# A change to a kernel

A Trainium2 kernel in Tile. Each change is traced through the code before it is run; then its result is given, and at the end why.

## The inputs

From the reference program:

~~~python
kernel_name = 'mk_adj_resnorm_d2_adj_512_2eb7de'
def setup_inputs(seed: int = 0):
    np.random.seed(seed)
    _w = jnp.asarray
    def _rec_inputs():
        import jax
        import jax.numpy as jnp
        _gk = jax.random.key(seed)
        x = -0.000929 + 1 * jax.random.normal(jax.random.fold_in(_gk, 1), (32, 512, 512), jnp.float32)
        _a = jax.random.bernoulli(jax.random.fold_in(_gk, 2), 0.03125, (512, 512))
        adj = _a.astype(jnp.int32)
        return x, adj
    x, adj = _rec_inputs()
    def _L0_gnn_setup():
        import jax, jax.numpy as jnp
        import numpy as np
        B, K, DIN, DOUT = (32, 64, 512, 512)
        key = jax.random.key(seed)
        k1, k2, k3, k4 = jax.random.split(key, 4)
        x = jax.random.normal(k1, (B, K, DIN), dtype=jnp.float32)
        adj = jax.random.randint(k2, (K, K), 0, 2, dtype=jnp.int32)
        W = jax.random.normal(k3, (DOUT, 2 * DIN), dtype=jnp.float32) * 0.02
        b = jax.random.normal(k4, (DOUT,), dtype=jnp.float32) * 0.02
        return {'x': x, 'adj': adj, 'W': W, 'b': b}
    _L0_gnn_all = _L0_gnn_setup()
    _L0_gnn_in = {k: v for k, v in _L0_gnn_all.items() if k in ('W', 'b', )}
    del _L0_gnn_all
    def _L1_gnn_setup():
        import jax, jax.numpy as jnp
        import numpy as np
        D_MODEL = 512
        NUM_HEADS = 8
        D_HEAD = D_MODEL // NUM_HEADS
        B, N = (4, 2048)
        key = jax.random.key(seed)
        ks = jax.random.split(key, 10)
        s = 1.0 / np.sqrt(D_MODEL)
        inp = {'h': jax.random.normal(ks[0], (B, N, D_MODEL), dtype=jnp.float32), 'adj': jax.random.randint(ks[1], (N, N), 0, 2, dtype=jnp.int32), 'Wq': jax.random.uniform(ks[2], (D_MODEL, D_MODEL), jnp.float32, -s, s), 'bq': jax.random.uniform(ks[3], (D_MODEL,), jnp.float32, -s, s), 'Wk': jax.random.uniform(ks[4], (D_MODEL, D_MODEL), jnp.float32, -s, s), 'bk': jax.random.uniform(ks[5], (D_MODEL,), jnp.float32, -s, s), 'Wv': jax.random.uniform(ks[6], (D_MODEL, D_MODEL), jnp.float32, -s, s), 'bv': jax.random.uniform(ks[7], (D_MODEL,), jnp.float32, -s, s), 'Wo': jax.random.uniform(ks[8], (D_MODEL, D_MODEL), jnp.float32, -s, s), 'bo': jax.random.uniform(ks[9], (D_MODEL,), jnp.float32, -s, s)}
        return inp
    _L1_gnn_all = _L1_gnn_setup()
    _L1_gnn_in = {k: v for k, v in _L1_gnn_all.items() if k in ('Wq', 'bq', 'Wk', 'bk', 'Wv', 'bv', 'Wo', 'bo', )}
    del _L1_gnn_all
    return {
        "x": x,
        "adj": adj,
        "L0_gnn_W": _L0_gnn_in["W"],
        "L0_gnn_b": _L0_gnn_in["b"],
        "L1_gnn_Wq": _L1_gnn_in["Wq"],
        "L1_gnn_bq": _L1_gnn_in["bq"],
        "L1_gnn_Wk": _L1_gnn_in["Wk"],
        "L1_gnn_bk": _L1_gnn_in["bk"],
        "L1_gnn_Wv": _L1_gnn_in["Wv"],
        "L1_gnn_bv": _L1_gnn_in["bv"],
        "L1_gnn_Wo": _L1_gnn_in["Wo"],
        "L1_gnn_bo": _L1_gnn_in["bo"],
    }
~~~

## The kernel

This version passes the check below.

~~~python
from contextlib import ExitStack
from types import SimpleNamespace
import concourse.bass as bass
import concourse.tile as tile
from concourse import mybir
from concourse.masks import make_identity
from concourse._compat import with_exitstack
FT = mybir.dt.float32
BF = mybir.dt.bfloat16
I32 = mybir.dt.int32
AF = mybir.ActivationFunctionType
OP = mybir.AluOpType
AX = mybir.AxisListType
P = 128
H = 8
EPS = 1e-5
BIG = 1e30
SAFE = 1e18
@with_exitstack
def gnn_attention_kernel(
    ctx: ExitStack,
    tc: tile.TileContext,
    x: bass.AP,
    adj: bass.AP,
    wiT: bass.AP,
    wjT: bass.AP,
    b0: bass.AP,
    wqT: bass.AP,
    bq: bass.AP,
    wkT: bass.AP,
    bk: bass.AP,
    wvT: bass.AP,
    bv: bass.AP,
    woT: bass.AP,
    bo: bass.AP,
    out: bass.AP,
):
    nc = tc.nc
    B, N, D = x.shape
    NC = N // P
    DC = D // P
    HP = H // 2
    HD = D // H
    QSCALE = HD ** -0.5
    assert N == 512 and D == 512 and HD == 64
    const = ctx.enter_context(tc.tile_pool(name="const", bufs=1))
    psum = ctx.enter_context(tc.tile_pool(name="psum", bufs=2, space=bass.MemoryType.PSUM))
    ctx.enter_context(tc.manual_schedule())
    fast = ctx.enter_context(ExitStack())
    pools = SimpleNamespace(work=fast.enter_context(tc.tile_pool(name="work", bufs=2)))
    def work(shape, name, bufs, dtype=FT):
        return pools.work.tile(shape, dtype, name=name, bufs=bufs)
    def mm_tile():
        return psum.tile([P, 512], FT, name="mm", bufs=2)
    def ov_tile():
        return psum.tile([P, 512], FT, name="ov", bufs=2)
    def sc_tile():
        return psum.tile([P, 2, N], FT, name="sc", bufs=2)
    XT, XD, AX_T, HT, MV = {}, {}, {}, {}, {}
    QT, KT, V, OT = {}, {}, {}, {}
    def rows(ap):
        return ap.rearrange("(c p) d -> p c d", p=P)
    def load_x(b):
        XT[b] = work([P, NC, D], "xh", 3)
        nc.sync.dma_start(XT[b], rows(x[b]))
    adj_i = work([P, NC, N], "l0", 3, I32)
    nc.sync.dma_start(adj_i, rows(adj))
    load_x(0)
    def load_w(name, src, eng):
        t = const.tile([P, DC, D], FT, name=name)
        eng.dma_start(t, rows(src))
        return t
    def load_row(name, src):
        t = const.tile([P, D], FT, name=name)
        nc.gpsimd.dma_start(t, bass.AP(tensor=src.tensor, offset=src.offset, ap=[[0, P], [1, D]]))
        return t
    def load_col(name, src):
        t = const.tile([P, DC], FT, name=name)
        nc.gpsimd.dma_start(t, src)
        return t
    wj = load_w("wj", wjT, nc.scalar)
    wi = load_w("wi", wiT, nc.scalar)
    ident = const.tile([P, P], FT, name="ident")
    make_identity(nc, ident)
    ones = const.tile([P, P], FT, name="ones")
    nc.gpsimd.memset(ones, 1.0)
    mhalf = const.tile([P, 1], FT, name="mhalf")
    nc.gpsimd.memset(mhalf, -0.5)
    b0_r = load_row("b0_r", b0)
    bv_r = load_row("bv_r", bv)
    bo_r = load_row("bo_r", bo)
    bq_c = load_col("bq_c", bq)
    bk_c = load_col("bk_c", bk)
    nc.gpsimd.tensor_scalar(bq_c, bq_c, QSCALE, 1.0, op0=OP.mult, op1=OP.mult)
    wv = load_w("wv", wvT, nc.sync)
    wq = load_w("wq", wqT, nc.sync)
    wk = load_w("wk", wkT, nc.scalar)
    wo = load_w("wo", woT, nc.scalar)
    load_x(1)
    adj_f = work([P, NC, N], "l0", 3)
    nc.vector.tensor_copy(adj_f, adj_i)
    adjT = const.tile([P, NC, N], FT, name="adjT")
    for jc in range(NC):
        pt = mm_tile()
        for ic in range(NC):
            nc.tensor.transpose(pt[:, ic * P:(ic + 1) * P], adj_f[:, ic, jc * P:(jc + 1) * P], ident)
        nc.scalar.copy(adjT[:, jc, :], pt)
    deg_c = const.tile([P, NC], FT, name="deg_c")
    nc.vector.reduce_sum(deg_c, adj_f, axis=AX.X)
    deg_r = const.tile([P, N], FT, name="deg_r")
    pd = mm_tile()
    for jc in range(NC):
        nc.tensor.matmul(pd, ones, adjT[:, jc, :], start=(jc == 0), stop=(jc == NC - 1))
    nc.scalar.copy(deg_r, pd)
    edge = const.tile([P, NC, N], BF, name="edge")
    nc.vector.tensor_scalar(edge, adjT, 0.0, None, op0=OP.not_equal)
    told = const.tile([P, B * HP], FT, name="told")
    def ln_stats(mv, y):
        st = work([P, 6], "st", 4)
        nc.vector.bn_stats(st, y)
        nc.vector.bn_aggr(mv[:, 0:2], st)
        nc.gpsimd.tensor_scalar(mv[:, 2:3], mv[:, 1:2], EPS, 1.0, op0=OP.add, op1=OP.mult)
        nc.gpsimd.tensor_tensor(mv[:, 3:4], mv[:, 2:3], mhalf, OP.pow)
    def ln_apply(mv, y):
        nc.vector.tensor_scalar(y, y, mv[:, 0:1], mv[:, 3:4], op0=OP.subtract, op1=OP.mult)
    def l0_gather(b, dc):
        xt = XT[b]
        if dc == 0:
            XD[b] = work([P, DC, N], "l0", 3)
            AX_T[b] = work([P, DC, N], "l0", 3)
        pt = mm_tile()
        for jc in range(NC):
            nc.tensor.transpose(pt[:, jc * P:(jc + 1) * P], xt[:, jc, dc * P:(dc + 1) * P], ident)
        nc.vector.tensor_mul(XD[b][:, dc, :], pt, deg_r)
        pm = mm_tile()
        for jc in range(NC):
            nc.tensor.matmul(pm, xt[:, jc, dc * P:(dc + 1) * P], adjT[:, jc, :],
                             start=(jc == 0), stop=(jc == NC - 1))
        nc.scalar.copy(AX_T[b][:, dc, :], pm)
    def l0_out(b, ic):
        y = XT[b][:, ic, :]
        nc.vector.scalar_tensor_tensor(y, b0_r, deg_c[:, ic:ic + 1], y, op0=OP.mult, op1=OP.add)
        pm = mm_tile()
        for w, src in ((0, XD[b]), (1, AX_T[b])):
            for dc in range(DC):
                nc.tensor.matmul(pm, src[:, dc, ic * P:(ic + 1) * P], (wi, wj)[w][:, dc, :],
                                 start=(w == 0 and dc == 0), stop=(w == 1 and dc == DC - 1))
        if ic > 0:
            ln_apply(MV[ic - 1], XT[b][:, ic - 1, :])
        nc.vector.tensor_add(y, y, pm)
        MV[ic] = work([P, 4], "mv", 8)
        ln_stats(MV[ic], y)
        if ic == NC - 1:
            ln_apply(MV[ic], y)
    def l0_norm(b, ic):
        y = XT[b][:, ic, :]
        if ic == 0:
            HT[b] = work([P, DC, N], "l0", 3)
        pt = mm_tile()
        for dc in range(DC):
            nc.tensor.transpose(pt[:, dc * P:(dc + 1) * P], y[:, dc * P:(dc + 1) * P], ident)
        nc.scalar.copy(HT[b][:, :, ic * P:(ic + 1) * P], pt.rearrange("p (c i) -> p c i", c=DC))
        nc.gpsimd.tensor_add(y, y, bo_r)
    def v_out(b, ic):
        if ic == 0:
            V[b] = work([P, NC, D], "v", 2)
        pm = mm_tile()
        for dc in range(DC):
            nc.tensor.matmul(pm, HT[b][:, dc, ic * P:(ic + 1) * P], wv[:, dc, :],
                             start=(dc == 0), stop=(dc == DC - 1))
        nc.vector.tensor_add(V[b][:, ic, :], pm, bv_r)
    def q_out(b, hp):
        QT[b, hp] = work([P, N], "q", 6)
        pm = mm_tile()
        for dc in range(DC):
            nc.tensor.matmul(pm, wq[:, dc, hp * P:(hp + 1) * P], HT[b][:, dc, :],
                             start=(dc == 0), stop=(dc == DC - 1))
        nc.scalar.activation(QT[b, hp], pm, AF.Identity, bias=bq_c[:, hp:hp + 1], scale=QSCALE)
    def k_out(b, hp):
        KT[b, hp] = work([P, N], "k", 6)
        pm = mm_tile()
        for dc in range(DC):
            nc.tensor.matmul(pm, wk[:, dc, hp * P:(hp + 1) * P], HT[b][:, dc, :],
                             start=(dc == 0), stop=(dc == DC - 1))
        nc.scalar.activation(KT[b, hp], pm, AF.Identity, bias=bk_c[:, hp:hp + 1], scale=1.0)
    E, ES, PV, RL = {}, {}, {}, {}
    def scores(b, hp, kc):
        ps = sc_tile()
        for s in range(2):
            r = slice(s * HD, (s + 1) * HD)
            nc.tensor.matmul(ps[:, s, :], KT[b, hp][r, kc * P:(kc + 1) * P], QT[b, hp][r, :],
                             start=True, stop=True)
        e = E[kc] = work([P, 2, N], "e", 5)
        nc.scalar.activation(e, ps, AF.Exp)
        nc.vector.tensor_tensor(e, e, edge[:, kc:kc + 1, :].to_broadcast([P, 2, N]), op=OP.mult)
        if kc == 1:
            ES[hp] = work([P, 2, N], "es", 2)
            nc.vector.tensor_add(ES[hp], E[0], E[1])
        elif kc > 1:
            nc.vector.tensor_add(ES[hp], ES[hp], e)
    def values(b, hp, half):
        if half == 0:
            PV[hp] = ov_tile()
        for kc in range(2 * half, 2 * half + 2):
            for s in range(2):
                c0 = hp * P + s * HD
                nc.tensor.matmul(PV[hp][s * HD:(s + 1) * HD, :], V[b][:, kc, c0:c0 + HD], E[kc][:, s, :],
                                 start=(kc == 0), stop=(kc == NC - 1))
    def sums(b, hp):
        pl = ov_tile()
        for s in range(2):
            nc.tensor.matmul(pl[s * HD:(s + 1) * HD, :], ones[:, :HD], ES[hp][:, s, :], start=True, stop=True)
        RL[hp] = (pl, work([P, N], "rl", 2))
    def invert(b, hp, part):
        pl, rl = RL[hp]
        c = slice(part * N // 2, (part + 1) * N // 2)
        nc.vector.reciprocal(rl[:, c], pl[:, c])
    def scale(b, hp):
        pl, rl = RL[hp]
        j = b * HP + hp
        t = work([P, N], "junk", 1)
        nc.vector.tensor_tensor_reduce(t, pl, rl, 1.0, 0.0, OP.add, OP.add, told[:, j:j + 1])
        OT[b, hp] = work([P, N], "oT", 6)
        nc.vector.tensor_mul(OT[b, hp], PV[hp], rl)
    def proj(b, ic):
        y = XT[b][:, ic, :]
        pm = mm_tile()
        for hp in range(HP):
            nc.tensor.matmul(pm, OT[b, hp][:, ic * P:(ic + 1) * P], wo[:, hp, :],
                             start=(hp == 0), stop=(hp == HP - 1))
        nc.vector.tensor_add(y, y, pm)
        MV[b, ic] = work([P, 4], "mv", 8)
        ln_stats(MV[b, ic], y)
    def store(b):
        for ic in range(NC):
            ln_apply(MV.pop((b, ic)), XT[b][:, ic, :])
        nc.sync.dma_start(rows(out[b]), XT.pop(b))
    MM, TR, PAIR = 0.86, 0.13, 0.9
    def first(b):
        f = [(4 * (MM + TR), l0_gather, b, dc) for dc in range(DC)]
        return f
    def second(b):
        out_ = [(8 * MM, l0_out, b, ic) for ic in range(NC)]
        norm = [(4 * TR, l0_norm, b, ic) for ic in range(NC)]
        v = [(4 * MM, v_out, b, ic) for ic in range(NC)]
        q = [(4 * MM, q_out, b, hp) for hp in range(HP)]
        k = [(4 * MM, k_out, b, hp) for hp in range(HP)]
        return [out_[0], out_[1], norm[0], out_[2], norm[1], out_[3], norm[2], v[0], v[1], norm[3],
                v[2], v[3], q[0], k[0], q[1], k[1], q[2], k[2], q[3], k[3]]
    def last(b):
        return [(4 * MM, proj, b, ic) for ic in range(NC)] + [(0.0, store, b)]
    def run(f):
        f[1](*f[2:])
    for f in first(0) + second(0):
        run(f)
    STEPS = 2 * HP
    for b in range(B + 1):
        todo = first(b + 1) if b + 1 < B else []
        if b > 0:
            todo = todo + last(b - 1)
        if b + 1 < B:
            todo = todo + second(b + 1)
        total, done, at = sum(f[0] for f in todo), 0.0, 0
        extra = []
        for step in range(STEPS):
            if b < B:
                hp, half = divmod(step, 2)
                scores(b, hp, 2 * half)
                scores(b, hp, 2 * half + 1)
                if step > 0:
                    ph, phalf = divmod(step - 1, 2)
                    values(b, ph, phalf)
                    if phalf == 1:
                        sums(b, ph)
                        extra = [(invert, b, ph, 0), (invert, b, ph, 1), (scale, b, ph)]
            if step == 0 and b > 0:
                values(b - 1, HP - 1, 1)
                sums(b - 1, HP - 1)
                extra = [(invert, b - 1, HP - 1, 0), (invert, b - 1, HP - 1, 1), (scale, b - 1, HP - 1)]
            if step == 5 and b + 2 < B:
                load_x(b + 2)
            while at < len(todo) and done < total * (step + 1) / STEPS - 1e-6:
                while extra and todo[at][1] is proj:
                    g = extra.pop(0)
                    g[0](*g[1:])
                run(todo[at])
                done += todo[at][0]
                at += 1
                if extra:
                    g = extra.pop(0)
                    g[0](*g[1:])
            for g in extra:
                g[0](*g[1:])
            extra = []
        for f in todo[at:]:
            run(f)
    tot = const.tile([P, 1], FT, name="tot")
    nc.vector.reduce_sum(tot, told, axis=AX.X)
    pd = mm_tile()
    nc.tensor.matmul(pd[:, 0:1], ones, tot, start=True, stop=True)
    nc.vector.tensor_scalar(tot, pd[:, 0:1], SAFE, None, op0=OP.is_lt)
    again = const.tile([P, 1], I32, name="again")
    nc.vector.tensor_scalar(again, tot, -1.0, 1.0, op0=OP.mult, op1=OP.add)
    fast.close()
    flag = nc.values_load(again[0:1, 0:1], min_val=0, max_val=1)
    with tc.If(flag > 0), tc.tile_pool(name="general", bufs=1) as pools.work:
        adj_i = work([P, NC, N], "l0", 3, I32)
        nc.sync.dma_start(adj_i, rows(adj))
        bias_m = work([P, NC, N], "bias_m", 1)
        nc.vector.tensor_scalar(bias_m, adj_i, 0.0, -BIG, op0=OP.is_equal, op1=OP.mult)
        any_c = work([P, NC], "any_c", 1)
        nan_c = work([P, NC], "nan_c", 1)
        nc.vector.reduce_max(any_c, bias_m, axis=AX.X)
        nc.vector.tensor_scalar(any_c, any_c, 0.0, None, op0=OP.is_equal)
        nc.vector.reciprocal(nan_c, any_c)
        nc.vector.tensor_scalar(nan_c, nan_c, 0.0, None, op0=OP.mult)
        with tc.For_i(0, B, 1) as b:
            g = "general"
            XT[g] = work([P, NC, D], "xh", 1)
            nc.sync.dma_start(XT[g], x[bass.ds(b, 1)].rearrange("o (c p) d -> p (o c) d", p=P))
            for f in first(g) + second(g):
                run(f)
            for hp in range(HP):
                OT[g, hp] = work([P, N], "oT", HP)
                for qb in range(NC):
                    ps = sc_tile()
                    pr = work([P, 2, N], "pr", 2)
                    sm = work([P, 8], "sm", 2)
                    pT = work([P, 2, NC, P], "pT", 2)
                    for s in range(2):
                        r = slice(s * HD, (s + 1) * HD)
                        nc.tensor.matmul(ps[:, s, :], QT[g, hp][r, qb * P:(qb + 1) * P], KT[g, hp][r, :],
                                         start=True, stop=True)
                    for s in range(2):
                        nc.vector.tensor_tensor_reduce(pr[:, s, :], ps[:, s, :], bias_m[:, qb, :], 1.0, -3.0e38,
                                                       OP.add, OP.max, sm[:, s:s + 1])
                    nc.vector.tensor_scalar(sm[:, 2:4], sm[:, 0:2], -1.0, nan_c[:, qb:qb + 1],
                                            op0=OP.mult, op1=OP.add)
                    for s in range(2):
                        nc.scalar.activation(pr[:, s, :], pr[:, s, :], AF.Exp, bias=sm[:, 2 + s:3 + s], scale=1.0,
                                             accum_out=sm[:, 4 + s:5 + s])
                    nc.vector.reciprocal(sm[:, 6:8], sm[:, 4:6])
                    for s in range(2):
                        nc.vector.tensor_scalar(pr[:, s, :], pr[:, s, :], sm[:, 6 + s:7 + s], None, op0=OP.mult)
                        pt = mm_tile()
                        for kc in range(NC):
                            nc.tensor.transpose(pt[:, kc * P:(kc + 1) * P], pr[:, s, kc * P:(kc + 1) * P], ident)
                        nc.vector.tensor_copy(pT[:, s].rearrange("p c i -> p (c i)"), pt)
                    pm = ov_tile()
                    for kc in range(NC):
                        for s in range(2):
                            c0 = hp * P + s * HD
                            nc.tensor.matmul(pm[s * HD:(s + 1) * HD, :P], V[g][:, kc, c0:c0 + HD], pT[:, s, kc, :],
                                             start=(kc == 0), stop=(kc == NC - 1))
                    nc.scalar.copy(OT[g, hp][:, qb * P:(qb + 1) * P], pm[:, :P])
            for ic in range(NC):
                proj(g, ic)
            for ic in range(NC):
                ln_apply(MV.pop((g, ic)), XT[g][:, ic, :])
            nc.sync.dma_start(out[bass.ds(b, 1)].rearrange("o (c p) d -> p (o c) d", p=P), XT.pop(g))
def kernel(**inputs):
    import numpy as _np
    import concourse.bacc as _bacc
    import concourse.tile as _tile
    from concourse import mybir as _mybir
    from concourse.bass_utils import run_bass_kernel_spmd as _run
    a = {k: _np.asarray(v) for k, v in inputs.items()}
    D = a["x"].shape[-1]
    W = a["L0_gnn_W"]
    laid = {
        "x": a["x"],
        "adj": a["adj"],
        "wiT": W[:, :D].T,
        "wjT": W[:, D:].T,
        "b0": a["L0_gnn_b"],
        "wqT": a["L1_gnn_Wq"].T,
        "bq": a["L1_gnn_bq"].reshape(-1, 128).T,
        "wkT": a["L1_gnn_Wk"].T,
        "bk": a["L1_gnn_bk"].reshape(-1, 128).T,
        "wvT": a["L1_gnn_Wv"].T,
        "bv": a["L1_gnn_bv"],
        "woT": a["L1_gnn_Wo"].T,
        "bo": a["L1_gnn_bo"],
    }
    nc = _bacc.Bacc("TRN2", target_bir_lowering=False, num_devices=1)
    arrays, args = {}, []
    for name, v in laid.items():
        v = _np.ascontiguousarray(v)
        arrays[f"in_{name}_dram"] = v
        args.append(nc.dram_tensor(f"in_{name}_dram", v.shape, _mybir.dt.from_np(v.dtype), kind="ExternalInput").ap())
    args.append(nc.dram_tensor("out_0_dram", a["x"].shape, _mybir.dt.float32, kind="ExternalOutput").ap())
    with _tile.TileContext(nc) as tc:
        gnn_attention_kernel(tc, *args)
    r = _run(nc, [arrays], core_ids=[0])
    return r.results[0]["out_0_dram"]
~~~

## The check

Each version is built for the chip and then run in the instruction-level simulator with its race detector on. The run must end, and the outputs must be finite and agree with the reference within bounds. A version can fail by a data race, a semaphore race, a deadlock, NaN or inf, wrong values, a read of memory that it has not written, or a refusal by the build. The simulator fills memory that was never written with NaN and refuses most reads of bytes that still belong to an earlier tile. Tile gives a tile its slot at its first write; tiles of one tag take their slots in the order in which the code first writes them, while other ready work may be reordered; a deadlock over slots is found when the kernel is built.

## Change 1, to the kernel above

~~~diff
--- before.py
+++ after.py
@@ -6,6 +6,7 @@
 from concourse.masks import make_identity
 from concourse._compat import with_exitstack
 FT = mybir.dt.float32
+FR = mybir.dt.float32r
 BF = mybir.dt.bfloat16
 I32 = mybir.dt.int32
 AF = mybir.ActivationFunctionType
@@ -99,12 +100,15 @@
     load_x(1)
     adj_f = work([P, NC, N], "l0", 3)
     nc.vector.tensor_copy(adj_f, adj_i)
-    adjT = const.tile([P, NC, N], FT, name="adjT")
-    for jc in range(NC):
-        pt = mm_tile()
-        for ic in range(NC):
-            nc.tensor.transpose(pt[:, ic * P:(ic + 1) * P], adj_f[:, ic, jc * P:(jc + 1) * P], ident)
-        nc.scalar.copy(adjT[:, jc, :], pt)
+    def turned(adj_f):
+        t = work([P, NC, N], "l0", 3)
+        for jc in range(NC):
+            pt = mm_tile()
+            for ic in range(NC):
+                nc.tensor.transpose(pt[:, ic * P:(ic + 1) * P], adj_f[:, ic, jc * P:(jc + 1) * P], ident)
+            nc.scalar.copy(t[:, jc, :], pt)
+        return t
+    adjT = turned(adj_f)
     deg_c = const.tile([P, NC], FT, name="deg_c")
     nc.vector.reduce_sum(deg_c, adj_f, axis=AX.X)
     deg_r = const.tile([P, N], FT, name="deg_r")
@@ -114,7 +118,12 @@
     nc.scalar.copy(deg_r, pd)
     edge = const.tile([P, NC, N], BF, name="edge")
     nc.vector.tensor_scalar(edge, adjT, 0.0, None, op0=OP.not_equal)
-    told = const.tile([P, B * HP], FT, name="told")
+    told = const.tile([P, B * HP + 1], FT, name="told")
+    adjR = const.tile([P, NC, N], FR, name="adjR")
+    nc.scalar.copy(adjR, adjT)
+    nc.vector.tensor_tensor(adj_f, adjT, adjR.bitcast(FT), op=OP.not_equal)
+    nc.vector.reduce_sum(told[:, B * HP:], adj_f.rearrange("p c i -> p (c i)"), axis=AX.X)
+    nc.vector.tensor_scalar(told[:, B * HP:], told[:, B * HP:], 2.0 * SAFE, None, op0=OP.mult)
     def ln_stats(mv, y):
         st = work([P, 6], "st", 4)
         nc.vector.bn_stats(st, y)
@@ -123,7 +132,15 @@
         nc.gpsimd.tensor_tensor(mv[:, 3:4], mv[:, 2:3], mhalf, OP.pow)
     def ln_apply(mv, y):
         nc.vector.tensor_scalar(y, y, mv[:, 0:1], mv[:, 3:4], op0=OP.subtract, op1=OP.mult)
-    def l0_gather(b, dc):
+    SPLIT = {}
+    def split(b, dc):
+        xs = XT[b][:, :, dc * P:(dc + 1) * P]
+        hi = work([P, NC, P], "xhi", 2, FR)
+        lo = work([P, NC, P], "xlo", 2, FR)
+        nc.scalar.copy(hi, xs)
+        nc.vector.tensor_sub(lo, xs, hi.bitcast(FT))
+        SPLIT[b, dc] = (hi, lo)
+    def l0_gather(b, dc, adjT=None):
         xt = XT[b]
         if dc == 0:
             XD[b] = work([P, DC, N], "l0", 3)
@@ -133,9 +150,20 @@
             nc.tensor.transpose(pt[:, jc * P:(jc + 1) * P], xt[:, jc, dc * P:(dc + 1) * P], ident)
         nc.vector.tensor_mul(XD[b][:, dc, :], pt, deg_r)
         pm = mm_tile()
-        for jc in range(NC):
-            nc.tensor.matmul(pm, xt[:, jc, dc * P:(dc + 1) * P], adjT[:, jc, :],
-                             start=(jc == 0), stop=(jc == NC - 1))
+        if adjT is None:
+            if dc == 0:
+                split(b, 0)
+            if dc + 1 < DC:
+                split(b, dc + 1)
+            parts = SPLIT.pop((b, dc))
+            for w in range(2):
+                for jc in range(NC):
+                    nc.tensor.matmul(pm, parts[w][:, jc, :], adjR[:, jc, :],
+                                     start=(w == 0 and jc == 0), stop=(w == 1 and jc == NC - 1))
+        else:
+            for jc in range(NC):
+                nc.tensor.matmul(pm, xt[:, jc, dc * P:(dc + 1) * P], adjT[:, jc, :],
+                                 start=(jc == 0), stop=(jc == NC - 1))
         nc.scalar.copy(AX_T[b][:, dc, :], pm)
     def l0_out(b, ic):
         y = XT[b][:, ic, :]
@@ -190,7 +218,7 @@
             r = slice(s * HD, (s + 1) * HD)
             nc.tensor.matmul(ps[:, s, :], KT[b, hp][r, kc * P:(kc + 1) * P], QT[b, hp][r, :],
                              start=True, stop=True)
-        e = E[kc] = work([P, 2, N], "e", 5)
+        e = E[kc] = work([P, 2, N], "e", 4)
         nc.scalar.activation(e, ps, AF.Exp)
         nc.vector.tensor_tensor(e, e, edge[:, kc:kc + 1, :].to_broadcast([P, 2, N]), op=OP.mult)
         if kc == 1:
@@ -220,7 +248,7 @@
         j = b * HP + hp
         t = work([P, N], "junk", 1)
         nc.vector.tensor_tensor_reduce(t, pl, rl, 1.0, 0.0, OP.add, OP.add, told[:, j:j + 1])
-        OT[b, hp] = work([P, N], "oT", 6)
+        OT[b, hp] = work([P, N], "oT", 5)
         nc.vector.tensor_mul(OT[b, hp], PV[hp], rl)
     def proj(b, ic):
         y = XT[b][:, ic, :]
@@ -236,9 +264,8 @@
             ln_apply(MV.pop((b, ic)), XT[b][:, ic, :])
         nc.sync.dma_start(rows(out[b]), XT.pop(b))
     MM, TR, PAIR = 0.86, 0.13, 0.9
-    def first(b):
-        f = [(4 * (MM + TR), l0_gather, b, dc) for dc in range(DC)]
-        return f
+    def first(b, *graph):
+        return [(4 * (MM + TR), l0_gather, b, dc, *graph) for dc in range(DC)]
     def second(b):
         out_ = [(8 * MM, l0_out, b, ic) for ic in range(NC)]
         norm = [(4 * TR, l0_norm, b, ic) for ic in range(NC)]
@@ -306,6 +333,10 @@
     with tc.If(flag > 0), tc.tile_pool(name="general", bufs=1) as pools.work:
         adj_i = work([P, NC, N], "l0", 3, I32)
         nc.sync.dma_start(adj_i, rows(adj))
+        adj_f = work([P, NC, N], "l0", 3)
+        nc.vector.tensor_copy(adj_f, adj_i)
+        adj_t = work([P, NC, N], "adj_t", 1)
+        nc.vector.tensor_copy(adj_t, turned(adj_f))
         bias_m = work([P, NC, N], "bias_m", 1)
         nc.vector.tensor_scalar(bias_m, adj_i, 0.0, -BIG, op0=OP.is_equal, op1=OP.mult)
         any_c = work([P, NC], "any_c", 1)
@@ -318,7 +349,7 @@
             g = "general"
             XT[g] = work([P, NC, D], "xh", 1)
             nc.sync.dma_start(XT[g], x[bass.ds(b, 1)].rearrange("o (c p) d -> p (o c) d", p=P))
-            for f in first(g) + second(g):
+            for f in first(g, adj_t) + second(g):
                 run(f)
             for hp in range(HP):
                 OT[g, hp] = work([P, N], "oT", HP)
~~~

### Trace

1. The hunks, in order.
 - `FR` names float32r.
 - adjT moves from `const` into a work tile, tag "l0" (3 slots of 8 KiB), filled by `turned`.
 - `told` grows to 129 columns. `adjR` (const, FR, 8 KiB) is new, with a comparison written into `adj_f`, a sum into `told[:, 128:]` and a scaling.
 - `split` adds tags "xhi" and "xlo", 2 slots of 2 KiB each, FR.
 - `l0_gather` gets a parameter `adjT=None`. The fast path uses 8 matmuls on hi/lo against `adjR`.
 - Tag "e" goes from 5 to 4 slots and tag "oT" from 6 to 5.
 - `first` passes an optional graph.
 - The general branch builds `adj_f`, a turned tile and `adj_t`.

2. Tag "l0". First writes run adj_i, adj_f, t, XD[0], AX_T[0], HT[0], and so on. XD[0] needs adj_i's slot, whose last reader is `nc.vector.tensor_copy(adj_f, adj_i)`. AX_T[0] needs t's slot, last read by the `not_equal` comparison with `adjR`. HT[0] needs adj_f's slot, last touched by the `reduce_sum` into `told`. All of these come earlier in the code, and the fast gather no longer reads adjT, because `adjT is None` sends it to `adjR`. In the general branch adj_i is last read by `bias_m` and t by the copy into `adj_t`, both before the loop. These close.

3. New operands. `adjR`, `hi` and `lo` are each written as FR by `nc.scalar.copy` or `nc.vector.tensor_sub` before any matmul reads them. Both matmul operands are FR, the moving width is 512 fp32 columns, and that is one bank. The `start` flag is true only at w=0, jc=0 and `stop` only at w=1, jc=3, so there is one group per bank. The Trainium skill's PSUM page states that the first matmul clears the bits and the rest add, which fits. Values: adj holds 0 and 1, exact in a rounded format, and x is carried as hi plus a rounded remainder. Precision closes.

4. `told[:, 128:]`. It is written by the sum and scaled in place, before `nc.vector.reduce_sum(tot, told, ...)`. For 0/1 the mismatch is 0, so the flag is unaffected. Columns 0 to 127 come from `scale`. No column is left unwritten.

5. `split` slots. At dc=0, parts 0 and 1 fill both slots. At dc=1, part 2 needs part 0's slot, whose readers are the dc=0 matmuls, already earlier in the code. At dc=3 none is added. All reads of XT[b] in `split` and `l0_gather` precede the in-place update in `l0_out`. Closed.

6. Space, in bytes.
 - Const: weights 49152, ident and ones 1024, rows 6144, deg_r 2048, edge 4096, adjR 8192, small ones about 736; about 71392.
 - Work: l0 24576, xh 24576, st and mv 384, v 16384, q and k 24576, e 16384, es 8192, rl 4096, junk 2048, oT 10240, xhi and xlo 8192; 139648.
 - The sum is 211040. The Trainium skill's SBUF page gives about 208 KiB usable, 212992. It fits by about 1.9 KiB. The general pool opens after `fast.close()` and is smaller.

7. Tag "e" with 4 slots. Each step writes two E tiles, then `values` reads the two of the step before. Step 1: E0 to E3 live, then `values(b,0,0)` frees E0 and E1. Step 2 writes two more into those. Across b, step 0 writes two while the last two of b-1 wait for `values(b-1,3,1)` in the same step. The peak is 4. Closed.

8. Tag "oT" with 5 slots, middle trip. total = 15.84 + 13.76 + 70.88 = 100.48, so 12.56 per step. Step 0 runs the four gathers (15.84). Step 1 runs proj 0, 1, 2 (26.16). At step 2 the next item is proj 3, so `while extra and todo[at][1] is proj` first runs `scale(b,0)`: OT[b-1,0..3] and OT[b,0] are live, 5 tiles. Then proj 3 frees four. It fits exactly.

9. Last trip with scores, b=31. `first` and `second` are absent, so todo is `last(30)`, total 13.76, 1.72 per step. Step 0 runs scale(30,3) and proj 0 (3.44). Step 1 runs none. Step 2 runs scale(31,0), then proj 1 (6.88); 5 tiles are live. Step 3 runs none. Step 4 (target 8.6) flushes scale(31,1) before proj 2. OT[30,0..3] are all still needed by proj 3, and OT[31,0] is live, so OT[31,1] is a sixth tile with 5 slots. proj 3 comes only at step 6 (target 12.04).

10. Does the passing version contradict this count? With 6 slots, step 4 fits. At step 6 scale(31,2) is a seventh tile, so its `tensor_mul` waits. However, proj(30,3) is next on the tensor engine, its operands are ready and its mm slot is free, so it runs past the waiting vector engine and releases the four tiles. Order per engine suffices there.

11. The same test with 5 slots. The vector engine stands at `nc.vector.tensor_mul(OT[b, hp], PV[hp], rl)` for (31,1). In code order the tensor engine has proj(30,2), the scores of step 5, `values(31,2,0)`, the scores of step 6, `values(31,2,1)`, `sums(31,2)`, and only then proj(30,3). `values(31,2,0)` needs E tiles multiplied by `edge` in vector instructions issued after the waiting multiply. So multiply waits for proj(30,3), which waits behind values, which wait for vector work behind the multiply: a cycle if each engine keeps code order.

12. Can reordering break it? If vector work overtakes the multiply, the masks and `values` proceed. `sums(31,2)` then wants an "ov" slot, both held by PV[1] and PV[2], and proj(30,3) would also have to overtake `sums`. That is possible for a scheduler that picks any ready work. The kernel enters `tc.manual_schedule()`, which points to written order; its exact effect is not printed.

13. Weighing. Numbers, space, new operands and tags "l0", "e", "xhi" close. The one fault is the oT slot count at b=31, step 4, which the build would meet as a cycle over slots. It fails if engine order is kept and passes only if work on both engines is reordered. The forecast is a deadlock, with real doubt.

Verdict before the run: it deadlocks (chance of passing: 36 in 100).

### Result

The version deadlocked.

~~~text
DeadlockException: Deadlock detected!
Tile oT_16204 (needed by I-16205, InstTensorTensor from kernel.py::252) is waiting for a slot of tag 'oT' (without tag= or offset=, a tile's tag is its name) of pool 'work' (bufs=5); all of that tag's slots are held by oT_15746, oT_15904, oT_16011, oT_16086, oT_16145.
If the tiles on a line above must be live at the same time, raise bufs= for their tag or give some of them another tag.
  line 423, in kernel: with _tile.TileContext(nc) as tc:
~~~

## Trying a fix

Step 9 found it: oT_16204, likely OT[31,1], waits in tag 'oT' with bufs=5. The five holders, oT_15746 through oT_16145, are likely OT[30,0..3] and OT[31,0]. Step 11 holds too. A repair must release the old four before step 4.

~~~diff
--- before.py
+++ after.py
@@ -307,5 +307,5 @@
             if step == 5 and b + 2 < B:
                 load_x(b + 2)
-            while at < len(todo) and done < total * (step + 1) / STEPS - 1e-6:
+            while at < len(todo) and done < total * (step + 1) / (STEPS if b + 1 < B else HP) - 1e-6:
                 while extra and todo[at][1] is proj:
                     g = extra.pop(0)
~~~

At b=31 the pace becomes 3.44 per step: proj 0 to 3 run in steps 0 to 3. scale(31,0) precedes proj 2 with five tiles live, and proj 3 releases four before scale(31,1) at step 4. Earlier trips keep their order, and b=32 needs only four tiles. No space is added, whereas a sixth slot would bring about 213088 bytes against about 212800. The float32r path has not yet been run and could hide a second fault. Chance of passing: 84 in 100.

The patched version passed the check.

The pass confirms that releasing the four old tiles sooner cures the fault; the patched version was not run on a chip. It gives up the spread of `last(30)` over eight steps. "Step 11 holds too" is false of its named call: the blocked one is `values(31,2,1)`. "A repair must release the old four before step 4" is too strong: by step 10, a sixth slot paid for elsewhere serves too.

## Why change 1 failed

A tile's slot is free only when its last access has run, and where each engine keeps written order, as under `tc.manual_schedule()` here, that access must not wait behind work that needs an instruction queued after the write in want of the slot. The rule follows from slots given at first write and from each queue's order. Before the change, six slots held every tile live at step 4, and at step 6 proj 3 was next on the tensor queue with nothing to wait for.

On a chip. The build stops while the instructions are being ordered, so no program exists and nothing reaches a chip.

The trace in hindsight. The forecast was right, decided by the count in step 9 and the cycle that step 11 describes, though with one call misnamed.

Step 11 is false where it says "`values(31,2,0)` needs E tiles multiplied by `edge` in vector instructions issued after the waiting multiply". Those tiles are masked in step 4, before `scale` for (31,1). The first blocked call is `values(31,2,1)`, whose tiles are masked in step 5; the cycle still closes.

Step 13 is also false where it says that the version "passes only if work on both engines is reordered": `proj(30,3)` overtaking `values(31,2,1)` and `sums(31,2)` on the tensor queue would be enough, since its operands and its "mm" slot wait on nothing behind the multiply.

Steps 12 and 13 left open whether reordering would break the cycle, since the effect of `tc.manual_schedule()` is not printed. The message settles that it did not. The peak of 5 in step 8 holds, and the pass of the kernel before the change, with 6 slots, supports step 10. The patched version's pass bears out the sum in step 6 as far as fitting goes, and shows no second fault in the float32r path.

To carry over. When a change lowers a tag's slot count, count its live tiles in the last loop trips too, where less filler work can postpone the final reader. Then check whether that reader stands, on its own queue, behind work that needs instructions queued after the waiting write.
